# A change to a kernel

A Trainium2 kernel in raw Bass. Each change is traced through the code before it is run; then its result is given, and at the end why.

## The inputs

From the reference program:

~~~python
kernel_name = 'mk_vit_tower_d1_tok_img768_r4_505d01'
~~~

The reference program's inputs, by name, type and shape:

~~~text
x: float32 [32, 3, 96, 96]
L0_tok_stem_w: float32 [96, 3, 4, 4]
L0_tok_stem_b: float32 [96]
L0_tok_bn1_g: float32 [96]
L0_tok_bn1_b: float32 [96]
L0_tok_bn1_m: float32 [96]
L0_tok_bn1_v: float32 [96]
L0_tok_off_w: float32 [32, 96, 4, 4]
L0_tok_off_b: float32 [32]
L0_tok_dcn_w: float32 [192, 96, 4, 4]
L0_tok_dcn_b: float32 [192]
L0_tok_bn2_g: float32 [192]
L0_tok_bn2_b: float32 [192]
L0_tok_bn2_m: float32 [192]
L0_tok_bn2_v: float32 [192]
L0_attn_W_qkv: float32 [192, 576]
L0_attn_W_proj: float32 [192, 192]
L0_attn_b_proj: float32 [192]
L0_attn_gamma: float32 [192]
L0_attn_beta: float32 [192]
L0_attn_random_features: float32 [64, 16]
L0_ffn_Wg: float32 [3, 192]
L0_ffn_W1: float32 [3, 192, 768]
L0_ffn_b1: float32 [3, 768]
L0_ffn_W2: float32 [3, 768, 192]
L0_ffn_b2: float32 [3, 192]
~~~

## The kernel

This version passes the check below. Parts that the changes do not touch are left out, as marked.

~~~python
from contextlib import ExitStack
import numpy as np
import concourse.bass as bass
from concourse import mybir
F32 = mybir.dt.float32
I32 = mybir.dt.int32
ALU = mybir.AluOpType
ACT = mybir.ActivationFunctionType
AX = mybir.AxisListType
IMAGES, CIN, SIDE = 32, 3, 96
STRIDE = 4
C1, C2 = 96, 192
GRID = SIDE // STRIDE
OUT_SIDE = GRID // STRIDE
TOK_IMG = OUT_SIDE * OUT_SIDE
TAPS = STRIDE * STRIDE
GROUP = 8
GROUPS = IMAGES // GROUP
SUB = GROUP // 2
ROWS = SUB * GRID
TOK = GROUP * TOK_IMG
SUBTOK = TOK // 2
COLS = TOK * TAPS // 128
FULL = TOK // 128
REST = TOK - 128 * FULL
BATCH = 4
BATCHES = COLS // BATCH
SLOTS = 5
CHUNKS = BATCH * C1 // 128
QUADS = TAPS // BATCH
CELL = 4 * C1
PIXEL = 2 * C1
PAD = GRID
HEADS, DH, M = 12, 16, 64
PAIRS = HEADS // 2
VW = DH + 1
EXPERTS, FF = 3, 768
FCH = FF // 128
# ... lines 39 to 44 stand in the diff
    p = np.arange(128)[:, None]
    col = np.arange(COLS)[None, :]
    full = col < FULL * TAPS
    tok = np.where(full, 128 * (col // TAPS) + p, 128 * FULL + p % 32)
    tap = np.where(full, BATCH * (col % BATCH) + col % TAPS // BATCH, 4 * (col - FULL * TAPS) + p // 32)
    py, px = tok % TOK_IMG // OUT_SIDE, tok % OUT_SIDE
    point = np.stack([STRIDE * py + tap // STRIDE, STRIDE * px + tap % STRIDE], 2)
    row = PAD + tok // TOK_IMG * GRID * GRID
    r = np.arange(128)[:, None]
    c = np.arange(4 * M)[None, :]
    same_head = (r % 64) // DH == c // M
    head = np.where(r < 64, 1.0, -0.5) * same_head
# ... lines 57 to 63 stand in the diff
        "point": point.reshape(128, 2 * COLS).astype(f),
        "row": row.astype(f),
        "head": head.astype(f),
        "own": (t[:, None] // TOK_IMG == np.arange(3)[None, :]).astype(f),
        "img": (img / TOK_IMG).reshape(128, 3 * GROUP).astype(f),
        "spread": spread.astype(f),
        "fold": (p % 32 == np.arange(32)[None, :]).astype(f),
    }
def build(nc, a, out):
    a = dict(a)
    w = {n.split("_", 2)[2] if n.startswith("L0_") else n: ap for n, ap in a.items()}
    table = nc.dram_tensor("cells", (PAD + GROUP * GRID * GRID, PIXEL), F32, kind="Internal").ap()
    out_rows = out.rearrange("b t c -> (b t) c")
    with ExitStack() as ctx:
        def sb(name, shape, dt=F32):
            return ctx.enter_context(nc.sbuf_tensor(name, shape, dt))
        def sem(name):
            return ctx.enter_context(nc.semaphore(name))
        ident = sb("ident_sb", [128, 128])
        point = sb("point_sb", [128, 2 * COLS])
        offb = sb("offb_sb", [128, 1])
# ... lines 85 to 91 stand in the diff
        w_stem = sb("w_stem", [96, 2, C1])
        w_off = sb("w_off", [C1, TAPS, 32])
        w_dcn = sb("w_dcn", [128, QUADS * CHUNKS, C2])
        w_qk = sb("w_qk", [96, 2, 6, 2, 64])
        w_v = sb("w_v", [96, 2, C2])
        w_proj = sb("w_proj", [96, 2, C2])
# ... lines 98 to 100 left out
        w_down = sb("w_down", [128, EXPERTS, FCH, C2])
        b_up = sb("b_up", [128, EXPERTS * FCH])
        b_down = sb("b_down", [128, EXPERTS, C2])
        gamma = sb("gamma_sb", [128, C2])
# ... lines 105 to 131 left out
        samp = shared[:, 0:2 * CHUNKS * 128].rearrange("p (a i t) -> p a i t", a=2, i=CHUNKS)
# ... lines 133 to 136 left out
        xn = sb("xn", [128, 3, C2])
# ... lines 138 to 153 left out
        xbar = sb("xbar", [96, 2, GROUP])
        logit = sb("logit", [GROUP, EXPERTS])
        rmax = sb("rmax", [GROUP, 1])
        rsum = sb("rsum", [GROUP, 1])
        prob = sb("prob", [GROUP, EXPERTS])
        hot = sb("hot", [GROUP, EXPERTS])
        chosen = sb("chosen", [GROUP, EXPERTS])
# ... lines 161 to 166 stand in the diff
        dcn_nat = hid[0:96, :, :, :].rearrange("p e f t -> p (e f t)")[:, 0:2 * C1 * TAPS].rearrange("o (m k) -> o m k", m=2)
        dcn_perm = w_down[0:96, :, :, :].rearrange("p e f c -> p (e f c)")[:, 0:2 * C1 * TAPS].rearrange(
            "o (m q n) -> o m q n", m=2, q=QUADS)
        off_nat = shared[0:32, 2 * C1 * TAPS:3 * C1 * TAPS]
        stem_nat = flat[0:96, 2 * HALF:2 * HALF + 192].rearrange("o (x k) -> o x k", x=2)
        ps = [ctx.enter_context(nc.psum_tensor(f"bank{i}", [128, 512], F32)) for i in range(8)]
        ld_stem, ld_small, ld_dcn, ld_attn, ld_ffn = (sem(n) for n in ("ld_stem", "ld_small", "ld_dcn", "ld_attn", "ld_ffn"))
        ld_bn, ld_offb, ld_nat = sem("ld_bn"), sem("ld_offb"), sem("ld_nat")
        xn_biased = sem("xn_biased")
        zeroed = sem("zeroed")
        nat_mm, nat_evac = sem("nat_mm"), sem("nat_evac")
        bn_ready, bn_chain, feat_ready = sem("bn_ready"), sem("bn_chain"), sem("feat_ready")
        x_in, x_ready = sem("x_in"), sem("x_ready")
        xt_mm, xt_evac = sem("xt_mm"), sem("xt_evac")
        stem_mm, bn_evac, h_ready = sem("stem_mm"), sem("bn_evac"), sem("h_ready")
        ht_mm, ht_even, ht_odd, h_stored = sem("ht_mm"), sem("ht_even"), sem("ht_odd"), [sem("h_stored0"), sem("h_stored1")]
        off_mm, part_ready, off_tok = sem("off_mm"), sem("part_ready"), sem("off_tok")
        idx_chain, idx_ready = sem("idx_chain"), sem("idx_ready")
# ... lines 185 to 190 stand in the diff
        ln_chain, xn_ready = sem("ln_chain"), sem("xn_ready")
        t2_mm, t2_evac = sem("t2_mm"), sem("t2_evac")
        qk_mm, q_copied, q_squared = sem("qk_mm"), sem("q_copied"), sem("q_squared")
        v_mm, v_evac = sem("v_mm"), sem("v_evac")
        feat_mm, exp_done = sem("feat_mm"), sem("exp_done")
        kv_mm, kv_lo, kv_hi = sem("kv_mm"), sem("kv_lo"), sem("kv_hi")
        o_first = sem("o_first")
        out_mm, o_chain, o_evac, xa_ready = sem("out_mm"), sem("o_chain"), sem("o_evac"), sem("xa_ready")
        t3_mm, t3_evac = sem("t3_mm"), sem("t3_evac")
        proj_mm, ln2_chain, xf_ready = sem("proj_mm"), sem("ln2_chain"), sem("xf_ready")
        t4_mm, t4_evac = sem("t4_mm"), sem("t4_evac")
        rt_mm, rt_copied, logit_mm = sem("rt_mm"), sem("rt_copied"), sem("logit_mm")
        chosen_ready, spread_mm, gates_ready = sem("chosen_ready"), sem("spread_mm"), sem("gates_ready")
        gate_chain, logit_chain, logit_ready, prob_exp = sem("gate_chain"), sem("logit_chain"), sem("logit_ready"), sem("prob_exp")
        up_mm, gelu_done, down_mm, y_added = sem("up_mm"), sem("gelu_done"), sem("down_mm"), sem("y_added")
        y_biased, stored = sem("y_biased"), sem("stored")
        edges = sem("edges")
        pool_turns, dve_turns = sem("pool_turns"), sem("dve_turns")
        IN_SBUF = 2
        def running(k):
            if k < IN_SBUF:
                return acc[:, k % 3, :, :, :]
            return ps[k % 2][:, 0:CHUNKS * 128].rearrange("p (i j c) -> p i j c", i=CHUNKS, j=BATCH)
        def ring_slot(k):
            return (k + 3) % SLOTS
        def slot_done(g, k):
            per = [ring_slot(i) for i in range(BATCHES)]
            return 16 * BATCH * (g * per.count(ring_slot(k)) + per[:k + 1].count(ring_slot(k)))
        EARLY = 3
        HALF_CELLS = PAD + (SUB * GRID - 1) * GRID
        DOWN_PLACES = (((7, 0), (4, 0), (4, 256)), ((7, 0), (4, 0), (4, 256)), ((7, 0), (6, 0), (4, 0)))
# ... lines 222 to 231 stand in the diff
            def __init__(self, eng, s, g, per, n=0):
                self.eng, self.s, self.g, self.per, self.n = eng, s, g, per, n
            def add(self, ins):
                self.n += 1
                ins.then_inc(self.s, 1)
# ... lines 237 to 239 left out
            def link(self, ins):
                self.add(ins)
# ... lines 242 to 249 left out
        def _(sp):
            def load_images(g, s):
                if s == 1 or later(g):
                    sp.wait_ge(x_ready, 2 * g + s)
                for b in range(SUB):
                    img = w["x"][bass.ds(g * GROUP + (SUB * s + b), 1)]
                    sp.dma_start(xs[GRID * b:GRID * (b + 1), :, :].rearrange("y (c k) x -> y c (k x)", c=CIN),
                                 img.rearrange("n c (y k) x -> (n y) c (k x)", k=STRIDE)).then_inc(x_in, 16)
            def store_cells(g):
                if later(g):
                    for k in range(SLOTS - 1, BATCHES):
                        sp.wait_ge(gathered[ring_slot(k)], slot_done(g - 1, k))
                for s in range(2):
                    sp.wait_ge(ht_even, 6 * g + 3 * (s + 1))
                    sp.wait_ge(ht_odd, 6 * g + 3 * (s + 1))
                    for slot in range(2):
                        first = PAD + s * SUB * GRID * GRID - slot * GRID
                        dst = table[first:first + ROWS * GRID, slot * C1:(slot + 1) * C1]
                        sp.dma_start(dst.rearrange("(p x) c -> p x c", p=ROWS), ht[:, s, :, :]).then_inc(h_stored[s], 16)
# ... lines 269 to 274 stand in the diff
            sp.dma_start(stem_nat[:, 1, 48:96], w["stem_w"].rearrange("o c k l -> o (c k l)")).then_inc(ld_stem, 16)
            sp.dma_start(ident[:, :], w["ident"]).then_inc(ld_stem, 16)
            load_images(0, 0)
            load_images(0, 1)
            sp.dma_start(off_nat, w["off_w"].rearrange("o c k l -> o (c k l)")).then_inc(ld_small, 16)
            sp.dma_start(point[:, :], w["point"]).then_inc(ld_small, 16)
            sp.dma_start(rowbase[:, :], w["row"]).then_inc(ld_small, 16)
            sp.dma_start(fold[:, :], w["fold"]).then_inc(ld_small, 16)
            sp.dma_start(headmask[:, :], w["head"][0:64, :]).then_inc(ld_small, 16)
            sp.dma_start(w_feat[64:128, :], w["head"][64:128, :]).then_inc(ld_small, 16)
            sp.dma_start(own[:, :], w["own"]).then_inc(ld_small, 16)
            sp.dma_start(dcn_nat, w["dcn_w"].rearrange("(m o) c k l -> o m (c k l)", m=2)).then_inc(ld_dcn, 16)
            load_images(1, 0)
            load_images(1, 1)
            sp.wait_ge(zeroed, 4)
            zeros = kv[:, :, :, :, :].rearrange("p t q i c -> p (t q i c)")
            last = GROUP * GRID * GRID
# ... lines 292 to 301 stand in the diff
            sp.dma_start(w_v[:, :, :], w["W_qkv"][:, 2 * C2:].rearrange("(t p) n -> p t n", t=2)).then_inc(ld_attn, 16)
# ... lines 303 to 308 stand in the diff
            for e in range(EXPERTS):
                sp.dma_start(w_down[:, e, :, :], w["W2"][e].rearrange("(f p) n -> p f n", p=128)).then_inc(ld_ffn, 16)
            sp.dma_start(b_down[:, :, :], w["b2"].rearrange("e n -> (e n)").partition_broadcast(128)).then_inc(ld_ffn, 16)
            def step(g, has_last, has_next):
                if has_next:
                    if has_last:
# ... lines 315 to 317 left out
                if has_last:
                    store_out(g - 1)
            steps(step)
            store_out(GROUPS - 1)
            sp.wait_ge(stored, 16 * 3 * GROUPS + 1)
        @block.gpsimd
        def _(pool):
# ... lines 325 to 337 left out
            def gather(g):
                pool.wait_ge(idx_ready, 2 * g + 2)
                pool.wait_ge(h_stored[0], 32 * (g + 1))
                for k in range(BATCHES):
                    if k == EARLY:
                        pool.wait_ge(h_stored[1], 32 * (g + 1))
                    if k >= SLOTS:
                        pool.wait_ge(combined, BATCH * (BATCHES * g + (k - SLOTS + 1)))
                    elif later(g):
                        last = max(i for i in range(BATCHES) if ring_slot(i) == ring_slot(k))
                        pool.wait_ge(combined, BATCH * (BATCHES * (g - 1) + last + 1))
                    pool.sem_inc(pool_turns, 1)
                    for j in range(BATCH):
                        col = BATCH * k + j
                        pool.indirect_dma_start(
                            ring[:, ring_slot(k), j, :], None, table[0:HALF_CELLS, :] if k < EARLY else table,
                            bass.IndirectOffsetOnAxis(ap=cell[:, col:col + 1], axis=0)).then_inc(gathered[ring_slot(k)], 16)
# ... lines 355 to 366 left out
        def _(pe):
# ... lines 368 to 385 left out
            def stem_rows(g):
                for s in range(2):
                    for j in range(6):
                        u = 6 * s + j
                        pe.wait_ge(h_ready, 6 * g + (3 * s + j // 2 + 1))
                        if u < 2:
                            if later(g):
                                pe.wait_ge(combined, BATCH * BATCHES * g)
# ... lines 394 to 437 left out
            def dcn_turn(g, k):
                n = BATCHES * g + k
# ... lines 440 to 442 left out
                elif later(g):
# ... lines 444 to 446 left out
                for i in range(CHUNKS):
                    mm = pe.transpose(ps[2][:, 128 * i:128 * i + 128],
                                      acc[:, k % 3, i, :, :].rearrange("p j c -> p (j c)"), ident[:, :])
# ... lines 450 to 467 stand in the diff
                elif k == 1:
                    up(g, 0, 4, 2)
                elif k == 2:
                    down(g, 0, 0)
                elif k == 3:
                    spread_gates(g)
                    up(g, 1, 0, 2)
                elif k == 4:
                    down(g, 0, 1)
                elif k == 5:
                    down(g, 0, 2)
                elif k == 6:
                    up(g, 1, 2, 2)
                elif k == 7:
                    up(g, 1, 4, 2)
                else:
                    down(g, 1, 0)
            def dcn(g, has_last, has_next):
                for k in range(BATCHES):
                    dcn_turn(g, k)
                    if has_last:
                        last_pieces(g - 1, k)
                    if has_last and has_next and k == BATCHES - 1:
                        stem_x(g + 1, 0, 0, 2)
# ... lines 492 to 497 stand in the diff
                    pe.wait_ge(ready, 3 * g + t + 1)
                    for m in range(2):
                        mm = pe.transpose(ps[m][0:96, t0:t0 + n], src[0:n, t, 96 * m:96 * m + 96], ident[0:n, 0:n])
                mm.then_inc(s, 1)
            def query_key(g, n, has_next):
# ... lines 503 to 505 left out
                elif has_next and n < 2:
                    pe.wait_ge(bn_evac, 12 * (g + 2))
                elif has_next:
                    pe.wait_ge(idx_ready, 2 * g + 4)
                elif n == 2:
                    pe.wait_ge(y_added, 9 * g - 3)
# ... lines 512 to 515 left out
            def value(g, t):
                t0, n = TILES[t]
# ... lines 518 to 534 left out
            def features(g):
                pe.wait_ge(v_evac, 3 * (g + 1))
                for u in range(12):
# ... lines 538 to 542 left out
                    bank = ps[u % 4]
                    if u < 6:
                        t0, n = TILES[u // 2]
# ... lines 546 to 567 left out
            def attend(g):
                pe.wait_ge(exp_done, 12 * (g + 1))
                for u in range(6):
                    t, b = u // 2, u % 2
                    t0, n = TILES[t]
# ... lines 573 to 582 left out
            def project(g):
                pe.wait_ge(t3_evac, 2 * (g + 1))
                for t, (t0, n) in enumerate(ROWTILES):
                    for kt in range(2):
                        mm = pe.matmul(ps[2 + t][0:n, 0:C2], lnT[:, kt, t0:t0 + n], w_proj[:, kt, :],
                                       start=(kt == 0), stop=(kt == 1))
                    mm.then_inc(proj_mm, 1)
            def route(g):
                for m in range(2):
                    for t, (t0, n) in enumerate(ROWTILES):
                        mm = pe.matmul(ps[2][0:96, GROUP * m:GROUP * (m + 1)], xf[0:n, t, 96 * m:96 * m + 96], img[0:n, t, :],
                                       start=(t == 0), stop=(t == 2))
                mm.then_inc(rt_mm, 1)
            def logits(g):
                pe.wait_ge(rt_copied, g + 1)
                for kt in range(2):
                    mm = pe.matmul(ps[3][0:GROUP, 0:EXPERTS], xbar[:, kt, :], w_gate[:, kt, :], start=(kt == 0), stop=(kt == 1))
# ... lines 600 to 607 stand in the diff
                    pe.wait_ge(t4_evac, 2 * (g + 1))
                for f in range(first, first + count):
                    n = FCH * e + f
                    if n >= 2:
                        pe.wait_ge(gelu_done, 18 * g + (n - 1))
                    for kt in range(2):
                        mm = pe.matmul(ps[5 + n % 2][:, 0:TOK], w_up[:, kt, e, 128 * f:128 * f + 128], xfT[:, kt, :],
                                       start=(kt == 0), stop=(kt == 1))
                    mm.then_inc(up_mm, 1)
            def down(g, e, t):
                t0, n = ROWTILES[t]
                pe.wait_ge(gelu_done, 18 * g + 6 * (e + 1))
                if e == 0 and t == 1:
# ... lines 621 to 629 stand in the diff
            pe.wait_ge(ld_bn, 16 * 10)
            pe.transpose(ps[5][0:96, 192:207], bn_nat[:, :], ident[0:15, 0:15])
            for i in range(2):
# ... lines 633 to 658 left out
            for s in range(2):
                stem_x(1, s)
                stem_products(1, s)
# ... lines 662 to 667 stand in the diff
                    pe.wait_ge(ld_img, 32)
                    pe.wait_ge(feat_ready, 1)
                if has_last and has_next:
# ... lines 671 to 679 left out
                channels(g, xn, xn_ready, t2_mm, ROWTILES)
# ... lines 681 to 686 left out
                if has_last:
                    up(g - 1, 2, 0, 1)
                channels(g, xa, xa_ready, t3_mm, TILES)
                if has_last:
                    up(g - 1, 2, 1, 1)
# ... lines 692 to 704 stand in the diff
                    pe.wait_ge(y_added, 9 * g)
                up(g, 0, 1, 1)
# ... lines 707 to 721 stand in the diff
                act.wait_ge(stem_mm, 12 * g + 6)
                for j in range(3):
                    act.wait_ge(xt_mm, 6 * g + 3 + j + 1)
                    act.activation(xt[:, 4 * j:4 * j + 4, :], ps[5 + (3 + j) % 2][0:96, 0:4 * ROWS],
                                   ACT.Copy).then_inc(xt_evac, 1)
            def stem_bn(g, s):
                if later(g):
                    act.wait_ge(off_mm, 2 * (g - 1) + (s + 1))
                for i in range(6):
                    n = 6 * s + i
                    act.wait_ge(stem_mm, 12 * g + n + 1)
                    first = 8 * (i // 2) + i % 2
                    act.activation(h[:, s, first:first + 7:2, :], ps[2 + n % 2][0:C1, 0:4 * ROWS], ACT.Identity,
                                   bias=bn_bias[:, 0:1], scale=bn_scale[:, 0:1]).then_inc(bn_evac, 1)
            def stem_ht(g):
                for s in range(2):
                    if g == 0:
                        scale_dcn(s)
                    for j in range(0, 6, 2):
                        act.wait_ge(ht_mm, 12 * g + 6 * s + j + 1)
                        act.activation(ht[:, s, 4 * j:4 * j + 4, :], ps[0][0:ROWS, 0:4 * C1], ACT.Copy).then_inc(ht_even, 1)
            def first_corners(g, k):
                act.wait_ge(gathered[ring_slot(k)], slot_done(g, k))
                if k >= IN_SBUF + 2:
                    act.wait_ge(combined, BATCH * (BATCHES * g + k - 1))
                elif k >= IN_SBUF:
                    act.wait_ge(ht_odd, 6)
                elif later(g):
                    act.wait_ge(samp_mm, BATCHES * g)
                for j in range(BATCH):
                    ins = act.activation(running(k)[:, :, j, :], ring[:, ring_slot(k), j, 0:C1].rearrange("p (i c) -> p i c", c=32),
                                         ACT.Copy, scale=corner[:, BATCH * k + j, 0, 0:1])
                ins.then_inc(first_corner, 1)
            def samp_copy(g, k):
                n = BATCHES * g + k
                act.wait_ge(samp_mm, n + 1)
                if n >= 2:
                    act.wait_ge(dcn_mm, n - 1)
                act.activation(samp[:, n % 2, :, :], ps[2][:, 0:CHUNKS * 128].rearrange("p (i t) -> p i t", i=CHUNKS),
                               ACT.Copy).then_inc(samp_evac, 1)
# ... lines 762 to 767 left out
            def dcn_weights(u):
                act.wait_ge(w_dcn_mm, u + 1)
                act.activation(w_dcn[:, 2 * u:2 * u + 2, :], ps[5 + u % 3][:, 0:2 * C2].rearrange("p (n c) -> p n c", n=2),
                               ACT.Copy).then_inc(w_dcn_evac, 1)
# ... lines 772 to 775 left out
            def last_pieces(g, k):
                if k == 0:
                    gelus(g, 0, 2, 2)
                elif k == 1:
                    gelus(g, 0, 4, 2)
                elif k == 3:
                    gelus(g, 1, 0, 2)
                elif k == 6:
                    gelus(g, 1, 2, 2)
# ... lines 785 to 791 stand in the diff
                    act.wait_ge(out_mm, 6 * g)
                for k in range(IN_SBUF, IN_SBUF + 2):
                    first_corners(g, k)
                for k in range(BATCHES):
                    if IN_SBUF <= k < BATCHES - 2:
                        first_corners(g, k + 2)
                    samp_copy(g, k)
                    if has_last and k == 0:
# ... lines 800 to 805 stand in the diff
                act.wait_ge(s, g + 1)
                for m in range(2):
                    act.activation(dst[:, m, :], ps[m][0:96, 0:TOK], ACT.Copy).then_inc(done, 1)
            def squares(g):
                for n in range(6):
                    act.wait_ge(qk_mm, 6 * g + n + 1)
                    act.activation(qk[64:128, n, :], ps[2 + n % 3][64:128, 0:TOK], ACT.Square).then_inc(q_squared, 1)
            def exps(g):
                for u in range(12):
                    act.wait_ge(feat_mm, 12 * g + u + 1)
                    bank = ps[u % 4]
                    if u < 6:
                        n = TILES[u // 2][1]
                        w0, w1 = (0, 512) if u % 2 == 0 else (512, 768)
                        act.activation(kp[0:n, u // 2, w0:w1], bank[0:n, 0:w1 - w0], ACT.Exp).then_inc(exp_done, 1)
                    else:
                        act.activation(qp[:, u - 6, :], bank[:, 0:TOK], ACT.Exp).then_inc(exp_done, 1)
            def kv_high(g):
                for u in range(6):
# ... lines 825 to 828 left out
                    act.activation(kv[64:128, t, 3 * b:3 * b + 3, 0:ni, VW:2 * VW], src[:, :, 0:ni, VW:2 * VW],
                                   ACT.Copy).then_inc(kv_hi, 1)
# ... lines 831 to 868 left out
            act.activation(bias2, ps[5][0:1, 0:C2], ACT.Copy).then_inc(w_dcn_evac, 1)
# ... lines 870 to 901 left out
        def _(dve):
# ... lines 903 to 916 left out
            def leaky(g, s, first=0, last=3):
                for j in range(first, last):
                    dve.wait_ge(bn_evac, 12 * g + 6 * s + 2 * (j + 1))
                    part_h = h[:, s, 8 * j:8 * j + 8, :]
                    dve.scalar_tensor_tensor(part_h, part_h, SLOPE, part_h, ALU.mult, ALU.max).then_inc(h_ready, 1)
# ... lines 922 to 925 left out
            def part_copy(g):
                dve.wait_ge(off_mm, 2 * (g + 1))
                dve.tensor_scalar(part[:, :], ps[4][:, 0:TOK], offb[:, 0:1], None, ALU.add).then_inc(part_ready, 1)
            def sample_points(g):
# ... lines 930 to 946 left out
                dve.tensor_tensor(cell[:, :], cell_f[:, :], rowbase[:, :], ALU.add).then_inc(idx_ready, 1)
                dve.tensor_tensor(corner[:, :, :, :], hy, hx, ALU.mult).then_inc(idx_ready, 1)
                chain.end()
            def combine(g, first, last):
                chain = Chain(dve, comb_chain, g, 2 * BATCH * BATCHES, 2 * BATCH * first)
                for k in range(first, last):
                    dve.wait_ge(first_corner, BATCHES * g + k + 1)
                    for c in range(1, 4):
                        for j in range(BATCH):
                            if c > 1:
                                chain.wait(2 * BATCH * k + BATCH * (c - 2) + j + 1)
                            if c == 3 and j == 0 and (k > 2 or k == 2 and later(g)):
                                dve.wait_ge(samp_mm, BATCHES * g + (k - 2))
                            part_sum = running(k)[:, :, j, :]
                            ins = dve.scalar_tensor_tensor(acc[:, k % 3, :, j, :] if c == 3 else part_sum,
# ... lines 962 to 966 left out
                            else:
                                ins.then_inc(combined, 1)
            def dcn_leaky(g, t):
                dve.wait_ge(z_evac, 3 * g + t + 1)
                part_h = h2[0:ROWTILES[t][1], t, :]
                dve.scalar_tensor_tensor(part_h, part_h, SLOPE, part_h, ALU.mult, ALU.max).then_inc(h2_ready, 1)
# ... lines 973 to 986 left out
            def norm_in(g):
# ... lines 988 to 990 left out
                for t, (t0, n) in enumerate(ROWTILES):
                    norm(t, n, xn, h2).then_inc(xn_ready, 1)
                dve.wait_ge(xn_ready, 3 * (g + 1))
                chain.end()
            def q_copies(g, first, last):
                for n in range(first, last):
                    dve.wait_ge(qk_mm, 6 * g + n + 1)
                    dve.tensor_copy(qk[0:64, n, :], ps[2 + n % 3][0:64, 0:TOK]).then_inc(q_copied, 1)
            def values(g, first, last):
                for t in range(first, last):
                    n = TILES[t][1]
                    dve.wait_ge(v_mm, 3 * g + t + 1)
                    for i in range(n // TOK_IMG):
                        dst = mv[0:n, t, i, :].rearrange("t (h c) -> t h c", c=VW)[:, :, 0:DH]
                        ins = dve.tensor_scalar(dst, ps[t % 2][0:n, 0:C2].rearrange("t (h c) -> t h c", c=DH),
                                                own[0:n, i:i + 1], None, ALU.mult)
                    ins.then_inc(v_evac, 1)
            def add_biases(g):
# ... lines 1009 to 1011 left out
                for t, (t0, n) in enumerate(ROWTILES):
                    ins = dve.tensor_tensor(xn[0:n, t, :], xn[0:n, t, :], b_proj[0:n, :], ALU.add)
                ins.then_inc(xn_biased, 1)
# ... lines 1015 to 1021 left out
            def outputs(g):
                chain = Chain(dve, o_chain, g, 2 * 2 + 6)
                for u in range(6):
# ... lines 1025 to 1030 left out
                    for i in range(1, images):
                        ins = dve.scalar_tensor_tensor(dst, src[:, :, i, :], own[0:n, i:i + 1], dst, ALU.mult, ALU.add)
                        if i < images - 1:
                            chain.link(ins)
                    ins.then_inc(o_evac, 1)
                    if b == 1:
# ... lines 1037 to 1040 left out
                        dve.tensor_tensor(xa[0:n, t, :].rearrange("t (h c) -> t h c", c=DH), ov[:, :, 0:DH],
                                          den[0:n, t, :].unsqueeze(2).to_broadcast([n, HEADS, DH]),
                                          ALU.mult).then_inc(xa_ready, 1)
# ... lines 1044 to 1065 left out
            def gate_copy(g):
                dve.wait_ge(rt_mm, g + 1)
                dve.tensor_copy(xbar[:, :, :], ps[2][0:96, 0:2 * GROUP].rearrange("c (m i) -> c m i", m=2)).then_inc(rt_copied, 1)
# ... lines 1069 to 1075 left out
            def gate(g):
                chain = Chain(dve, gate_chain, g, 8)
                dve.wait_ge(prob_exp, g + 1)
                chain.link(dve.tensor_reduce(rsum[:, :], prob[:, :], AX.X, ALU.add))
                chain.link(dve.reciprocal(rsum[:, :], rsum[:, :]))
                chain.link(dve.tensor_scalar(prob[:, :], prob[:, :], rsum[:, 0:1], None, ALU.mult))
# ... lines 1082 to 1084 left out
                chain.link(dve.tensor_tensor(rmax[:, :], hot[:, 0:1], hot[:, 1:2], ALU.add))
                chain.link(dve.tensor_tensor(hot[:, 2:3], hot[:, 2:3], rmax[:, :], ALU.is_gt))
                dve.tensor_tensor(chosen[:, :], prob[:, :], hot[:, :], ALU.mult).then_inc(chosen_ready, 1)
# ... lines 1088 to 1112 stand in the diff
            chain = Chain(dve, bn_chain, 0, 2 + RSQRT + 3)
            chain.link(dve.tensor_copy(bn[:, :, :], ps[5][0:96, 192:207]))
            chain.link(dve.tensor_scalar(bn_tmp[:, 0, :], bn[:, 4, :], EPS, None, ALU.add))
            rsqrt(chain, bn_scale[:, :], bn_tmp[:, 0, :], bn_tmp[:, 1, :].bitcast(I32), bn_bias[:, :])
            chain.link(dve.tensor_tensor(bn_scale[:, :], bn_scale[:, :], bn[:, 1, :], ALU.mult))
            chain.link(dve.tensor_tensor(bn_bias[:, :], bn[:, 0, :], bn[:, 3, :], ALU.subtract))
            chain.link(dve.tensor_tensor(bn_bias[:, :], bn_bias[:, :], bn_scale[:, :], ALU.mult))
            dve.tensor_tensor(bn_bias[:, :], bn_bias[:, :], bn[:, 2, :], ALU.add).then_inc(bn_ready, 1)
# ... lines 1121 to 1128 left out
            dve.tensor_tensor(w_feat[0:64, :].rearrange("p (h m) -> p h m", h=4),
                              ps[7][0:64, 64:128].unsqueeze(1).to_broadcast([64, 4, M]),
                              headmask[:, :].rearrange("p (h m) -> p h m", h=4), ALU.mult).then_inc(nat_evac, 1)
# ... lines 1132 to 1138 left out
            for t in range(3):
                unit = mv[:, t, :, :].rearrange("t i (h c) -> t i h c", c=VW)[:, :, :, DH]
                ins = dve.tensor_copy(unit, own[:, :].unsqueeze(2).to_broadcast([TT, 3, HEADS]))
            ins.then_inc(feat_ready, 1)
# ... lines 1143 to 1148 stand in the diff
                    gates_copy(g - 1)
                    combine(g, 5, 7)
                    add_expert(g - 1, 0)
                    combine(g, 7, BATCHES)
                else:
                    combine(g, 2, BATCHES)
                    leaky(g + 1, 0)
                    leaky(g + 1, 1)
                if has_last and has_next:
# ... lines 1158 to 1186 left out
                if has_last:
                    add_expert(g - 1, 2)
# ... lines 1189 to 1191 left out
                if not has_last:
                    dve.wait_ge(ld_ffn, 16 * 6)
            stem_xt(1)
# ... lines 1195 to 1204 stand in the diff
        "L0_attn_random_features", "L0_ffn_Wg", "L0_ffn_W1", "L0_ffn_b1", "L0_ffn_W2", "L0_ffn_b2"]
def kernel(**inputs):
# ... lines 1207 to 1223 left out
~~~

## The check

Each version is built for the chip and then run in the instruction-level simulator with its race detector on. The run must end, and the outputs must be finite and agree with the reference within bounds. A version can fail by a data race, a semaphore race, a deadlock, NaN or inf, wrong values, a read of memory that it has not written, or a refusal by the build. The simulator fills memory that was never written with NaN and refuses most reads of bytes that still belong to an earlier tile.

## Change 1, to the kernel above

~~~diff
--- before.py
+++ after.py
@@ -39,6 +39,8 @@
 TILES = ((0, 108), (108, 108), (216, 72))
 TT = 108
 ROWTILES = ((0, 128), (128, 128), (256, 32))
+SPREAD = 128 * (FULL + 1)
+ADD_ORDER = ((0, 1, 2), (0, 1, 2), (2, 0, 1))
 SLOPE = 0.01
 EPS = 1e-5
 def tables():
@@ -57,7 +59,8 @@
     t = np.arange(TT)
     row_tok = 128 * np.arange(3)[None, :] + np.arange(128)[:, None]
     img = row_tok[:, :, None] // TOK_IMG == np.arange(GROUP)[None, None, :]
-    spread = np.arange(TOK)[None, :] // TOK_IMG == np.arange(GROUP)[:, None]
+    spread_tok = np.concatenate([np.arange(TOK), np.tile(np.arange(128 * FULL, TOK), QUADS - 1)])
+    spread = spread_tok[None, :] // TOK_IMG == np.arange(GROUP)[:, None]
     f = np.float32
     return {
         "ident": np.eye(128, dtype=f),
@@ -85,7 +88,7 @@
         rowbase = sb("row_sb", [128, COLS])
         own = sb("own_sb", [TT, 3])
         img = sb("img_sb", [128, 3, GROUP])
-        spread = sb("spread_sb", [33, TOK + 32])
+        spread = sb("spread_sb", [33, SPREAD])
         ones, bias2 = spread[32:33, C2:C2 + 128], spread[32:33, 0:C2]
         fold = sb("fold_sb", [128, 32])
         headmask = sb("headmask", [64, 4 * M])
@@ -161,6 +164,7 @@
         gates = sb("gates", [128, 3, EXPERTS])
         hid = sb("hid", [128, 2, FCH, TOK])
         y = sb("y", [128, 3, C2])
+        y_parts = sb("y_parts", [128, C2])
         flat = ring[:, :, :, :].rearrange("p s b c -> p (s b c)")
         HALF = GRID * C1
         ht = flat[0:ROWS, 0:2 * HALF].rearrange("r (s x c) -> r s x c", s=2, c=C1)
@@ -185,6 +189,8 @@
         gathered = [sem(f"gathered{i}") for i in range(SLOTS)]
         first_corner, comb_chain, combined = sem("first_corner"), sem("comb_chain"), sem("combined")
         samp_mm, samp_evac = sem("samp_mm"), sem("samp_evac")
+        parts_evac, rest_mm = sem("parts_evac"), sem("rest_mm")
+        y_folded, y_rest = sem("y_folded"), sem("y_rest")
         dcn_mm, z_evac, h2_ready = sem("dcn_mm"), sem("z_evac"), sem("h2_ready")
         ones_ready, ld_img = sem("ones_ready"), sem("ld_img")
         dcn_scaled, w_dcn_mm, w_dcn_evac = sem("dcn_scaled"), sem("w_dcn_mm"), sem("w_dcn_evac")
@@ -222,10 +228,10 @@
         def tile_of(k):
             return k // QUADS
         def tokens_out(t):
-            return ps[3][:, C2 * t:C2 * (t + 1)] if t < FULL else ps[2][0:REST, 0:C2]
+            return ps[3][:, C2 * t:C2 * (t + 1)] if t < FULL else ps[2][0:REST, 256:256 + C2]
         def down_out(e, t):
             bank, first = DOWN_PLACES[e][t]
-            return ps[bank][0:ROWTILES[t][1], first:first + C2]
+            return ps[bank][:, first:first + C2]
         def later(g):
             return g > 0
         class Chain:
@@ -269,6 +275,8 @@
             def store_out(g):
                 sp.wait_ge(y_added, 9 * (g + 1))
                 for t, (t0, n) in enumerate(ROWTILES):
+                    if t == FULL:
+                        sp.wait_ge(y_rest, g + 1)
                     sp.dma_start(out_rows[bass.ds(g * TOK + t0, n), :], y[0:n, t, :]).then_inc(stored, 16)
             sp.sem_inc(stored, 1)
             sp.dma_start(stem_nat[:, 0, 0:48], w["stem_w"].rearrange("o c k l -> o (c k l)")).then_inc(ld_stem, 16)
@@ -292,10 +300,8 @@
             sp.dma_start(table[0:PAD, 0:C1], zeros[0:PAD, 0:C1]).then_inc(edges, 16)
             sp.dma_start(table[last:last + PAD, C1:], zeros[0:PAD, 0:C1]).then_inc(edges, 16)
             store_cells(0)
-            for k in range(SLOTS - 1, BATCHES):
-                sp.wait_ge(gathered[ring_slot(k)], slot_done(0, k))
             sp.dma_start(img[:, :, :], w["img"].rearrange("p (t i) -> p t i", t=3)).then_inc(ld_img, 16)
-            sp.dma_start(spread[0:GROUP, 0:TOK], w["spread"]).then_inc(ld_img, 16)
+            sp.dma_start(spread[0:GROUP, :], w["spread"]).then_inc(ld_img, 16)
             for n, kt in ((n, kt) for n in range(6) for kt in range(2)):
                 for d in range(2):
                     sp.dma_start(w_qk[:, kt, n, d, :], w["W_qkv"][96 * kt:96 * kt + 96, 64 * n:64 * n + 64]).then_inc(ld_attn, 16)
@@ -303,6 +309,8 @@
             sp.dma_start(w_proj[:, :, :], w["W_proj"].rearrange("(t p) n -> p t n", t=2)).then_inc(ld_attn, 16)
             for dst, name in ((gamma, "gamma"), (beta, "beta"), (b_proj, "b_proj")):
                 sp.dma_start(dst[:, :], w[name].partition_broadcast(128)).then_inc(ld_attn, 16)
+            for k in range(SLOTS - 1, BATCHES):
+                sp.wait_ge(gathered[ring_slot(k)], slot_done(0, k))
             for kt in range(2):
                 sp.dma_start(w_up[:, kt, :, :], w["W1"][:, 96 * kt:96 * kt + 96, :].rearrange("e p f -> p e f")).then_inc(ld_ffn, 16)
             sp.wait_ge(w_dcn_mm, 6)
@@ -450,18 +458,29 @@
                 mm.then_inc(samp_mm, 1)
             def dcn_products(g, k):
                 n, t = BATCHES * g + k, tile_of(k)
-                rows, out = ROWTILES[t][1], tokens_out(t)
                 pe.wait_ge(samp_evac, n + 1)
                 if k == 0 and later(g):
                     pe.wait_ge(logit_ready, g)
-                if k % QUADS == 0:
-                    pe.matmul(out, ones[:, 0:rows], bias2, start=True, stop=False)
-                for q in range(QUADS) if t == FULL else (k % QUADS,):
+                if t < FULL:
+                    if k % QUADS == 0:
+                        pe.matmul(tokens_out(t), ones, bias2, start=True, stop=False)
                     for i in range(CHUNKS):
-                        lhs = samp[:, n % 2, i, 32 * q:32 * q + 32] if t == FULL else samp[:, n % 2, i, :]
-                        mm = pe.matmul(out, lhs, w_dcn[:, CHUNKS * q + i, :], start=False,
-                                       stop=(q == QUADS - 1 and i == CHUNKS - 1))
+                        mm = pe.matmul(tokens_out(t), samp[:, n % 2, i, :], w_dcn[:, CHUNKS * (k % QUADS) + i, :], start=False,
+                                       stop=(k % QUADS == QUADS - 1 and i == CHUNKS - 1))
+                else:
+                    pe.matmul(ps[2][0:REST, 0:C2], ones[:, 0:REST], bias2, start=True, stop=False, skip_group_check=True)
+                    for i in range(CHUNKS):
+                        for q in range(QUADS):
+                            mm = pe.matmul(ps[2][32 * q:32 * q + 32, 0:C2], samp[:, n % 2, i, 32 * q:32 * q + 32],
+                                           w_dcn[:, CHUNKS * q + i, :], start=(q > 0 and i == 0), stop=(i == CHUNKS - 1),
+                                           skip_group_check=True)
                 mm.then_inc(dcn_mm, 1)
+            def fold_tokens(g):
+                pe.wait_ge(parts_evac, g + 1)
+                pe.matmul(tokens_out(FULL), fold[:, :], xn[:, FULL, :], start=True, stop=True).then_inc(rest_mm, 1)
+            def fold_experts(g):
+                pe.wait_ge(y_added, 9 * (g + 1))
+                pe.matmul(ps[7][0:REST, 256:256 + C2], fold[:, :], y_parts[:, :], start=True, stop=True).then_inc(y_folded, 1)
             def last_pieces(g, k):
                 if k == 0:
                     up(g, 0, 2, 2)
@@ -492,6 +511,8 @@
                     dcn_products(g, k)
                 if has_last:
                     down(g - 1, 1, 1)
+                fold_tokens(g)
+                if has_last:
                     down(g - 1, 1, 2)
             def channels(g, src, ready, s, tiles):
                 for t, (t0, n) in enumerate(tiles):
@@ -600,8 +621,8 @@
                 mm.then_inc(logit_mm, 1)
             def spread_gates(g):
                 pe.wait_ge(chosen_ready, g + 1)
-                for t, (t0, n) in enumerate(ROWTILES):
-                    mm = pe.matmul(ps[4][0:n, 4 * t:4 * t + 3], spread[0:GROUP, t0:t0 + n], chosen[:, :], start=True, stop=True)
+                for t in range(FULL + 1):
+                    mm = pe.matmul(ps[4][:, 4 * t:4 * t + 3], spread[0:GROUP, 128 * t:128 * t + 128], chosen[:, :], start=True, stop=True)
                 mm.then_inc(spread_mm, 1)
             def up(g, e, first=0, count=FCH):
                 if e == 0 and first == 0:
@@ -621,9 +642,16 @@
                     pe.wait_ge(gates_ready, g + 1)
                 if e > 0:
                     pe.wait_ge(y_added, 9 * g + 3 * e)
+                if e == 0 and t == 0 and later(g):
+                    pe.wait_ge(y_rest, g)
                 for f in range(FCH):
-                    mm = pe.matmul(down_out(e, t), hid[:, e % 2, f, t0:t0 + n],
-                                   w_down[:, e, f, :], start=(f == 0), stop=(f == FCH - 1))
+                    if t < FULL:
+                        mm = pe.matmul(down_out(e, t), hid[:, e % 2, f, t0:t0 + n],
+                                       w_down[:, e, f, :], start=(f == 0), stop=(f == FCH - 1))
+                    else:
+                        q = f % 4
+                        mm = pe.matmul(down_out(e, t)[32 * q:32 * q + 32, :], hid[:, e % 2, f, t0:t0 + n],
+                                       w_down[:, e, f, :], start=(f < 4), stop=(f + 4 >= FCH), skip_group_check=True)
                 mm.then_inc(down_mm, 1)
             pe.wait_ge(ld_stem, 48)
             pe.wait_ge(zeroed, 3)
@@ -662,6 +690,8 @@
             def step(g, has_last, has_next):
                 if has_last:
                     logits(g - 1)
+                if g >= 2:
+                    fold_experts(g - 2)
                 dcn(g, has_last, has_next)
                 if not has_last:
                     pe.wait_ge(ld_attn, 16 * 29)
@@ -692,13 +722,13 @@
                 project(g)
                 if has_last:
                     up(g - 1, 2, 2, 4)
+                    down(g - 1, 2, 2)
                     down(g - 1, 2, 0)
-                    down(g - 1, 2, 1)
                 channels(g, xf, xf_ready, t4_mm, ROWTILES)
                 if not has_last:
                     pe.wait_ge(ld_ffn, 16 * 6)
                 if has_last:
-                    down(g - 1, 2, 2)
+                    down(g - 1, 2, 1)
                 route(g)
                 up(g, 0, 0, 1)
                 if has_last:
@@ -707,15 +737,17 @@
             steps(step)
             g = GROUPS - 1
             logits(g)
+            fold_experts(g - 1)
             up(g, 0, 2, 4)
             spread_gates(g)
             for e in range(EXPERTS):
                 if e + 1 < EXPERTS:
                     up(g, e + 1, 0, 2)
-                for t in range(3):
+                for t in ADD_ORDER[e]:
                     down(g, e, t)
                 if e + 1 < EXPERTS:
                     up(g, e + 1, 2, 4)
+            fold_experts(g)
         @block.scalar
         def _(act):
             def stem_xt(g):
@@ -785,7 +817,10 @@
                 elif k == 7:
                     gelus(g, 1, 4, 2)
             def z_copy(g, t):
-                act.wait_ge(dcn_mm, BATCHES * g + (2 * QUADS if t < FULL else BATCHES))
+                if t < FULL:
+                    act.wait_ge(dcn_mm, BATCHES * g + 2 * QUADS)
+                else:
+                    act.wait_ge(rest_mm, g + 1)
                 act.activation(h2[0:ROWTILES[t][1], t, :], tokens_out(t), ACT.Copy).then_inc(z_evac, 1)
             def combine(g, has_last):
                 if later(g):
@@ -800,6 +835,8 @@
                         prob_exps(g - 1)
                     if has_last:
                         last_pieces(g - 1, k)
+                act.wait_ge(dcn_mm, BATCHES * (g + 1))
+                act.activation(xn[:, FULL, :], ps[2][:, 0:C2], ACT.Copy).then_inc(parts_evac, 1)
                 for t in range(3):
                     z_copy(g, t)
             def copy_banks(g, s, dst, done):
@@ -1088,25 +1125,36 @@
                 chain.end()
             def gates_copy(g):
                 dve.wait_ge(spread_mm, g + 1)
-                for t, (t0, n) in enumerate(ROWTILES):
-                    ins = dve.tensor_copy(gates[0:n, t, :], ps[4][0:n, 4 * t:4 * t + 3])
+                for t in range(FULL + 1):
+                    ins = dve.tensor_copy(gates[:, t, :], ps[4][:, 4 * t:4 * t + 3])
                 ins.then_inc(gates_ready, 1)
                 dve.wait_ge(gates_ready, g + 1)
-            def add_expert(g, e, first=0, last=3):
-                if e == 0 and first == 0:
+            def add_expert(g, e):
+                if e == 0:
                     dve.wait_ge(stored, 48 * g + 1)
-                for t in range(first, last):
+                for t in ADD_ORDER[e]:
                     n = ROWTILES[t][1]
                     if e > 0:
-                        dve.wait_ge(y_added, 9 * g + (3 * e + t - 2))
+                        dve.wait_ge(y_added if t < FULL else y_biased, 9 * g + (3 * e + t - 2))
                     dve.scalar_tensor_tensor(y[0:n, t, :], b_down[0:n, e, :], gates[0:n, t, e:e + 1],
                                              (h3 if e == 0 else y)[0:n, t, :], ALU.mult, ALU.add).then_inc(y_biased, 1)
-                for t in range(first, last):
-                    n, u = ROWTILES[t][1], 3 * e + t
+                for place, t in enumerate(ADD_ORDER[e]):
+                    u = 3 * e + place
                     dve.wait_ge(down_mm, 9 * g + (u + 2 if e < 2 and t == 1 else u + 1))
                     dve.wait_ge(y_biased, 9 * g + u + 1)
-                    dve.scalar_tensor_tensor(y[0:n, t, :], down_out(e, t), gates[0:n, t, e:e + 1],
-                                             y[0:n, t, :], ALU.mult, ALU.add).then_inc(y_added, 1)
+                    if t < FULL:
+                        dve.scalar_tensor_tensor(y[:, t, :], down_out(e, t), gates[:, t, e:e + 1],
+                                                 y[:, t, :], ALU.mult, ALU.add).then_inc(y_added, 1)
+                    elif e == 0:
+                        dve.wait_ge(y_folded, g)
+                        dve.tensor_scalar(y_parts[:, :], down_out(e, t), gates[:, t, e:e + 1], None, ALU.mult).then_inc(y_added, 1)
+                    else:
+                        dve.wait_ge(y_added, 9 * g + 3 * e)
+                        dve.scalar_tensor_tensor(y_parts[:, :], down_out(e, t), gates[:, t, e:e + 1],
+                                                 y_parts[:, :], ALU.mult, ALU.add).then_inc(y_added, 1)
+            def rest_sum(g):
+                dve.wait_ge(y_folded, g + 1)
+                dve.tensor_tensor(y[0:REST, FULL, :], ps[7][0:REST, 256:256 + C2], y[0:REST, FULL, :], ALU.add).then_inc(y_rest, 1)
             dve.memset(ones, 1.0).then_inc(ones_ready, 1)
             dve.wait_ge(nat_mm, 1)
             dve.tensor_copy(w_stem[:, :, :], ps[5][0:96, 0:192]).then_inc(nat_evac, 1)
@@ -1143,6 +1191,8 @@
             def step(g, has_last, has_next):
                 if has_last:
                     gate_logits(g - 1)
+                    if g >= 2:
+                        rest_sum(g - 2)
                     combine(g, 2, 3)
                     gate(g - 1)
                     combine(g, 3, 5)
@@ -1195,10 +1245,12 @@
             combine(0, 0, 2)
             steps(step)
             gate_logits(GROUPS - 1)
+            rest_sum(GROUPS - 2)
             gate(GROUPS - 1)
             gates_copy(GROUPS - 1)
             for e in range(EXPERTS):
                 add_expert(GROUPS - 1, e)
+            rest_sum(GROUPS - 1)
 _INS = ["x", "L0_tok_stem_w", "L0_tok_stem_b", "L0_tok_bn1_g", "L0_tok_bn1_b", "L0_tok_bn1_m", "L0_tok_bn1_v",
         "L0_tok_off_w", "L0_tok_off_b", "L0_tok_dcn_w", "L0_tok_dcn_b", "L0_tok_bn2_g", "L0_tok_bn2_b", "L0_tok_bn2_m",
         "L0_tok_bn2_v", "L0_attn_W_qkv", "L0_attn_W_proj", "L0_attn_b_proj", "L0_attn_gamma", "L0_attn_beta",
~~~

### Trace

1. Hunks in order.
 - Constants: SPREAD = 128*3 = 384, and ADD_ORDER with its last row (2, 0, 1).
 - tables: `spread` widened to 288 + 3*32 = 384 columns. The SBUF tile follows.
 - New SBUF `y_parts` [128, 192]; new semaphores parts_evac, rest_mm, y_folded, y_rest.
 - tokens_out(2) moves to bank 2, columns 256:448. down_out now spans 128 partitions.
 - store_out waits on y_rest. On SP, the gathered waits move behind the img, spread and attention loads.
 - dcn_products, tile 2: four column quadrants. New fold_tokens and fold_experts.
 - spread_gates and gates_copy take 128 rows. down for t = 2 goes into four quadrants.
 - The PE step moves down(g-1, 2, 2) ahead of channels(xf), and down(g-1, 2, 1) behind it.
 - ACT: z_copy waits on rest_mm; a new copy goes into xn[:, 2, :].
 - DVE: add_expert is reordered; rest_sum is new.

2. Spread shape. Columns 256:384 hold tokens 256..287 four times. `ones` is spread[32:33, 192:320] and bias2 is 0:192, on partition 32; the DMA writes partitions 0:8. They do not meet, and 320 < 384. The matmul reads 128*t : 128*t+128 for t = 0..2, all written by the DMA.

3. Tile 2 of the DCN, k = 8. The bias matmul has start=True on partitions 0:32, then q = 0 accumulates for three chunks. q = 1..3 start at i = 0. The PSUM page scopes a start to bank × written quadrants, so these starts leave quadrant 0 alone. Does bank 2 still hold samples someone reads? `pe.wait_ge(samp_evac, n + 1)` closes that: ACT has copied columns 0:384.

4. Parts copy. ACT waits `dcn_mm >= 9*(g+1)`, copies 128 rows to xn[:, 2, :], and increments parts_evac. fold_tokens waits g+1, then writes bank 2 columns 256:448. Its start clears only bits, and the partials were already read. z_copy(2) waits rest_mm >= g+1. norm_in later overwrites xn behind z_evac and h2_ready, so behind the fold. The old xn of group g-1 was consumed before its xf_ready, which PE awaited in channels(xf) before dcn(g).

5. down for t = 2. f = 0..3 start quadrants 0..3; f = 4 and 5 add to quadrants 0 and 1. stop falls at f = 2, 3, 4, 5. All six products land, and the fold sums the four quadrants. Each uses K = 128 rows, so only column tiles differ. The start clears bits of the finished t = 1 group in bank 4 but not its data.

6. Counters in add_expert, group 0. For e = 1, y_biased >= 3 guards y tile 2, and y_added >= 3 guards y_parts. For e = 2, t = 2 waits y_biased >= 6; t = 0 waits y_added >= 4; t = 1 waits 5. The parts update waits y_added >= 6, which is e = 1's parts update. down_mm for e = 2 waits 7, 8, 9 in order 2, 0, 1, and PE issues 2, 0, 1. They agree.

7. y_parts reuse. Group g's e = 0 waits y_folded >= g. PE runs fold_experts(g-2) at the head of step g, after y_added >= 9*(g-1); group g-1's e = 0 comes afterwards and needs y_folded >= g-1. That holds. Bank 7 columns 256:448 are read by rest_sum(g-2), and down(g-1, 0, 0) waits y_rest >= g-1. This closes, with no cycle: DVE runs rest_sum before the combine and experts of that step. At the tail, fold_experts(2), rest_sum(2), then fold_experts(3), rest_sum(3) pair up.

8. SP reorder. img, spread, w_qk, w_v, w_proj and gamma loads now precede the gathered waits. Their named tiles are separate allocations in the printed lines; w_up and the later loads stay behind the waits. w_gate's allocation is in left-out lines.

9. Order of e = 2. DOWN_PLACES[2] is ((7,0), (6,0), (4,0)). So down(g-1, 2, 2) writes bank 4, columns 0:192, now on all 128 partitions. Who else holds bank 4 there? `project(g)` writes `ps[2 + t][0:n, 0:C2]` for t = 0, 1, 2; t = 2 is bank 4, partitions 0:32, columns 0:192. These are the same bytes.

10. New PE order in a step with has_last, for example g = 1: project(1), up(0, 2, 2, 4), down(0, 2, 2), down(0, 2, 0), channels(1, xf). Formerly down(0, 2, 2) stood after channels(1, xf), which waits `xf_ready` for all three tiles and thus for the reader of the projection. Only banks 7 and 6 were written before it. That protection is now gone.

11. Does another wait replace it? down(0, 2, 2) waits gelu_done >= 18 and y_added >= 6; the y_rest and gates_ready waits are for e = 0. up waits gelu_done up to 16. y_added = 6 means expert 1 was read from bank 4 columns 0:192 and 256:448. That must precede project(1), which overwrites those columns, so it says nothing about a read after project.

12. Does gelu_done imply the projection was read? It comes from ACT over banks 5 and 6. down(0, 2, 0) needed all 18 gelus before channels(xf) in the old order too, so these gelus cannot wait for t4_mm. The ACT and DVE step bodies are left out, but the signal chain proj_mm, ln2_chain, xf_ready puts the projection's read on the normalisation path, and no printed ACT gelu depends on it. The projection's last tile is read no earlier than its own proj_mm increment, while PE goes on at once.

13. Bank 6 move: down(0, 2, 1) after channels writes bank 6 once gelus are complete, and up(g, 0, 1, 1) waits y_added >= 9*g. This is sound. Bank 5 for up(g, 0, 0, 1) had its gelu finished. The final group's tail has no project after it and is clean.

14. Weighing. Counters, folds and quadrant starts close. The fault is in step 10: PE overwrites bank 4, partitions 0:32, columns 0:192, with no wait on the reader of project's third tile. The PSUM page treats even an overlap in bank × quadrant between engines as a collision. The race detector should report it at g = 1, before any value comparison; wrong values would be the consequence. The remaining doubt is an unseen wait in the ACT step that ties the last gelus to xf_ready. The forecast is an unordered access in PSUM.

Verdict before the run: it fails with a data race (chance of passing: 10 in 100).

### Result

The version failed with a data race.

~~~text
PsumBankConflict: PSUM bank conflict (core 0): PE WRITE(bank4) and the earlier DVE READ(bank4) both use PSUM bank 4, partitions 0-31, and nothing orders them: the earlier instruction is DVE instruction #546 and engine PE is only synchronized with DVE instructions through #543.
Prior Instruction I-5130 : DVE TensorTensor wait:S[proj_mm]>=6 out=[dt.float32@xn_set+384:[[576, 32], [1, 192]]] in=[dt.float32@bank4_set:[[512, 32], [1, 192]], dt.float32@xn_set+384:[[576, 32], [1, 192]]] op=AluOpType.add  update:S[ln2_chain]++1
Current Instruction I-1971 :  PE Matmult wait:S[y_added]>=6 out=[dt.float32@bank4_set:[[512, 32], [1, 192]]] in=[dt.float32@w_down_set+2304:[[3456, 128], [1, 192]], dt.float32@hid_set+256:[[3456, 128], [1, 32]]] start_tensor_calc=True stop_tensor_calc=False tile_size=(128, 32) tile_position=(0, 0) 
~~~

## Trying a fix

Steps 9 to 11 found this: down(0, 2, 2), the PE write waiting y_added>=6, meets DVE #546, which reads bank 4 after proj_mm>=6. Giving expert 2's early tile 2 bank 6 and its late tile 1 bank 4 keeps the new order and restores the protection.

~~~diff
--- before.py
+++ after.py
@@ -225,5 +225,5 @@
         EARLY = 3
         HALF_CELLS = PAD + (SUB * GRID - 1) * GRID
-        DOWN_PLACES = (((7, 0), (4, 0), (4, 256)), ((7, 0), (4, 0), (4, 256)), ((7, 0), (6, 0), (4, 0)))
+        DOWN_PLACES = (((7, 0), (4, 0), (4, 256)), ((7, 0), (4, 0), (4, 256)), ((7, 0), (4, 0), (6, 0)))
         def tile_of(k):
             return k // QUADS
~~~

The early product now writes bank 6 after all 18 gelus, and bank 4 is written only behind channels, which waits for xf_ready. The wait y_added >= 9*g stands before the next printed bank 6 write. The order 2, 0, 1 and all counts stay. The risk is a user of bank 4 or 6 in left-out lines, or a second race in the new folds or the moved loads; both look unlikely. Chance of passing: 84 in 100.

The patched version passed the check.

The run confirms that the patched table ends the reported race and that no other fault shows in the check; the patched version was not run on a chip. The patch cures the fault: it adds no wait, keeps the product order 2, 0, 1 and gives up no part of the change. The final group reads the same table, so no further printed place needs mending. The new folds and moved loads passed only together with it.

## Why change 1 failed

The deciding rule is that two engines need an order between them on one bank and quadrant. The Trainium skill's PSUM page says of hardware that a PE write against a VectorE read raises `PSUM_COLLISION`. Before the change, the same bank 4 product came after `channels`, whose wait on three `xf_ready` increments follows the read. A chip would be exposed too: a collision, or projection values overwritten before they are read (not run).

The trace in hindsight. The forecast was right. Steps 9 and 10 decided it: same bytes of bank 4, and the lost wait in `channels`. The message gives g = 1, as step 14 said.

Step 10, loose: "Only banks 7 and 6 were written before it" holds for the `down` products of expert 2 alone. `up(g - 1, 2, 2, 4)` also writes bank 5 (n = 14 and 16).

Step 11, false: "which overwrites those columns". `project` writes bank 4 columns 0:192 only, not 256:448.

Steps 11 and 12 leaned on left-out ACT and DVE bodies; the result settles that doubt, since no hidden wait orders the read. No second fault was named, and the patched version showed none.

To carry over. When a product is moved ahead of a wait on the same PE queue, look up the PSUM bank and quadrants it writes, and check that each earlier access to them by another engine is still ordered before it by some remaining wait.
